# A change to a kernel

A Trainium2 kernel in Tile for eight cores. Each change is traced through the code before it is run; then its result is given, and at the end why.

## The inputs

From the reference program:

~~~python
kernel_name = 'mk_seq_preln_d1_jaxref_r8_ea6a46'
_drawn_inputs = setup_float32
def setup_float32(seed: int=0):
    np.random.seed(seed)
    _w = jnp.asarray
    def _L0_attn_setup():
        import jax, jax.numpy as jnp
        import numpy as np
        NQ, NKV, HD, SW = (32, 8, 64, 64)
        QM = NQ // NKV
        def _rope_tables(L):
            inv_freq = (1.0 / 1024.0) ** jnp.linspace(0.0, 1.0, HD // 4)
            inv_freq = jnp.concatenate([inv_freq, jnp.zeros(HD // 4)])
            theta = jnp.arange(L, dtype=jnp.float32)[:, None] * inv_freq[None, :]
            return (jnp.cos(theta), jnp.sin(theta))
        def _apply_rope(x, cos, sin):
            x1, x2 = jnp.split(x, 2, axis=-1)
            return jnp.concatenate([x1 * cos + x2 * sin, -x1 * sin + x2 * cos], axis=-1)
        key = jax.random.key(0)
        k1, k2, k3 = jax.random.split(key, 3)
        B, L, D = (1, 256, 256)
        x = jax.random.normal(k1, (B, L, D), jnp.float32)
        W_qkv = jax.random.normal(k2, (D, (NQ + 2 * NKV) * HD), jnp.float32) * 0.02
        W_out = jax.random.normal(k3, (NQ * HD, D), jnp.float32) * 0.02
        s = jnp.zeros((1, NKV, QM), jnp.float32)
        return {'x': x, 'W_qkv': W_qkv, 'W_out': W_out, 's': s}
    _L0_attn_in = _L0_attn_setup()
    def _L0_ffn_setup():
        import math
        import jax, jax.numpy as jnp
        import numpy as np
        NUM_EXPERTS = 8
        TOP_K = 2
        CAP_FACTOR = 1.25
        D_MODEL = 256
        D_HIDDEN = 1024
        B, S = (4, 256)
        key = jax.random.key(0)
        ks = jax.random.split(key, 6)
        x = jax.random.normal(ks[0], (B, S, D_MODEL), dtype=jnp.float32)
        gating_w = jax.random.normal(ks[1], (D_MODEL, NUM_EXPERTS), dtype=jnp.float32) * (1.0 / math.sqrt(D_MODEL))
        w1 = jax.random.normal(ks[2], (NUM_EXPERTS, D_MODEL, D_HIDDEN), dtype=jnp.float32) * (1.0 / math.sqrt(D_MODEL))
        b1 = jnp.zeros((NUM_EXPERTS, D_HIDDEN), dtype=jnp.float32)
        w2 = jax.random.normal(ks[3], (NUM_EXPERTS, D_HIDDEN, D_MODEL), dtype=jnp.float32) * (1.0 / math.sqrt(D_HIDDEN))
        b2 = jnp.zeros((NUM_EXPERTS, D_MODEL), dtype=jnp.float32)
        return {'x': x, 'gating_w': gating_w, 'w1': w1, 'b1': b1, 'w2': w2, 'b2': b2}
    _L0_ffn_in = _L0_ffn_setup()
    _d = {'L0_attn_x': _L0_attn_in['x'], 'L0_attn_W_qkv': _L0_attn_in['W_qkv'], 'L0_attn_W_out': _L0_attn_in['W_out'], 'L0_attn_s': _L0_attn_in['s'], 'L0_ffn_gating_w': _L0_ffn_in['gating_w'], 'L0_ffn_w1': _L0_ffn_in['w1'], 'L0_ffn_b1': _L0_ffn_in['b1'], 'L0_ffn_w2': _L0_ffn_in['w2'], 'L0_ffn_b2': _L0_ffn_in['b2']}
    _x0 = _d['L0_attn_x']
    _d['L0_attn_x'] = jax.random.normal(jax.random.fold_in(jax.random.key(0), 1), (4, 512, 256), dtype=_x0.dtype)
    del _x0
    return _d
def setup_float32(seed=0):
    import zlib
    import numpy as np
    out = dict(_drawn_inputs(seed))
    spreads = {'L0_attn_s': (0.0, 0.1), 'L0_ffn_b1': (0.0, 0.1), 'L0_ffn_b2': (0.0, 0.1)}
    factors = {}
    for name, (base, spread) in spreads.items():
        noise = np.random.default_rng([zlib.crc32(name.encode()), seed]).standard_normal(out[name].shape)
        drawn = base * np.exp(spread * noise) if base else spread * noise
        out[name] = jnp.asarray(drawn.astype(out[name].dtype))
    for name, factor in factors.items():
        out[name] = (out[name] * factor).astype(out[name].dtype)
    return out
def setup_inputs():
    return {k: jnp.asarray(v).astype(jnp.bfloat16) for k, v in setup_float32(0).items()}
~~~

## The kernel

This version passes the check below. Parts that the changes do not touch are left out, as marked.

~~~python
from contextlib import ExitStack
import numpy as np
import ml_dtypes
import concourse.tile as tile
import concourse.bass as bass
from concourse import mybir
from concourse.libnrt import PhysicalAddress, get_dma_mask_from_physical, logical_to_physical_core_id
F32 = mybir.dt.float32
BF16 = mybir.dt.bfloat16
I32 = mybir.dt.int32
U32 = mybir.dt.uint32
ALU = mybir.AluOpType
ACT = mybir.ActivationFunctionType
AX = mybir.AxisListType
GROUPS = [list(range(8))]
S = 96
SU = 16
SI = S // SU
NB = 2
SP = NB * SU
EARLY = 1
NT = 2 * NB
S0 = NT * SU
OFF = (0, SI - NT)
CAP = 640.0
def input_shard_spec():
    return {"L0_attn_x": (("core_a", "core_b"), "hbm", None)}
def _shared_consts():
    p = np.arange(128)
    ident = np.eye(128)
    tri = (p[:, None] < p[None, :]).astype(np.float64)
    ones = np.ones((128, 128))
    trim0 = tri - 256.0 * ident
    trim1 = -tri - (257.0 - S) * ident
    i8 = np.broadcast_to(np.arange(8), (128, 8))
    q = np.arange(256)
    m0 = 1.0 - ((q[None, :] >= p[:, None]) & (q[None, :] < p[:, None] + 64))
    iota = np.broadcast_to(np.repeat(np.arange(S) - 256.0, 8), (128, S * 8))
    return np.concatenate([ident, trim0, trim1, ones, m0, i8, iota], axis=1).astype(ml_dtypes.bfloat16)
# ... lines 40 to 57 left out
def bc(ap, dim, n):
    a = ap.unsqueeze(dim)
    shape = list(a.shape)
    shape[dim] = n
    return a.to_broadcast(shape)
def kernel(tc: tile.TileContext, ins: dict, outs: list) -> None:
# ... lines 64 to 69 left out
    V, A, G, PE = nc.vector, nc.scalar, nc.gpsimd, nc.tensor
    sconst = nc.inline_tensor(_shared_consts(), name="sconst")
    cconst = nc.inline_tensor(_core_consts(), name="cconst")
    with ExitStack() as es:
        const = es.enter_context(tc.tile_pool(name="const", bufs=1))
        big = es.enter_context(tc.tile_pool(name="big", bufs=1))
        work = es.enter_context(tc.tile_pool(name="work", bufs=2))
        small = es.enter_context(tc.tile_pool(name="small", bufs=2))
        PS = bass.MemoryType.PSUM
        ps_o = es.enter_context(tc.tile_pool(name="ps_o", bufs=2, space=PS))
        ps_m = es.enter_context(tc.tile_pool(name="ps_m", bufs=2, space=PS))
        scores = es.enter_context(ExitStack())
        ps_s = scores.enter_context(tc.tile_pool(name="ps_s", bufs=2, space=PS))
        A.preload_act_table_set("natural_log_exp_and_others")
        xt = big.tile([128, 2, 256], BF16, name="xt")
        nc.sync.dma_start(out=xt[:], in_=x_flat.rearrange("(t p) d -> p t d", p=128))
        cst = const.tile([128, 776], BF16, name="cst")
# ... lines 87 to 89 left out
        wq = big.tile([128, 2, 3072], BF16, name="wq")
# ... lines 91 to 94 left out
        cc_t = const.tile([128, 200], F32, name="cc_t")
# ... lines 96 to 98 left out
        wo = big.tile([128, 16, 256], BF16, name="wo")
        sink = const.tile([128, 32], BF16, name="sink")
        nc.scalar.dma_start(out=sink[:], in_=s_in.rearrange("o g m -> (o g m)").unsqueeze(0).to_broadcast([128, 32]))
        gwb = const.tile([128, 2, 8], BF16, name="gwb")
        nc.scalar.dma_start(out=gwb[:], in_=gw.rearrange("(k p) e -> p k e", p=128))
        w1s = big.tile([128, 2, 1024], BF16, name="w1s")
        w2s = big.tile([128, 8, 256], BF16, name="w2s")
        b1b = const.tile([128, 8], BF16, name="b1b")
        b2b = const.tile([128, 256], BF16, name="b2b")
        iota = const.tile([128, S * 8], BF16, name="iota")
        def late_loads():
            for t in (wo[:, 0, 0:1], w1s[:, 0, 0:1], w2s[:, 0, 0:1], iota[:, 0:1], b1b[:, 0:1], b2b[:, 0:1]):
                G.tensor_copy(t, kTf[:, 3, 0:1])
            nc.sync.dma_start(out=wo[:], in_=wout.rearrange("(b p) n -> p b n", p=128))
            nc.sync.dma_start(out=iota[:], in_=sconst[:, 776:776 + S * 8])
            nc.sync.dma_start(out=w1s[:], in_=w1[bass.ds(pid, 1), :, :].rearrange("o (k p) h -> p (o k) h", p=128))
            nc.sync.dma_start(out=w2s[:], in_=w2[bass.ds(pid, 1), :, :].rearrange("o (k p) h -> p (o k) h", p=128))
            nc.sync.dma_start(out=b1b[:], in_=b1[bass.ds(pid, 1), :].rearrange("o (k p) -> p (o k)", p=128))
            nc.sync.dma_start(out=b2b[:], in_=b2[bass.ds(pid, 1), :].to_broadcast([128, 256]))
            G.tensor_copy(b1f[:], b1b[:])
        epsc = const.tile([128, 1], F32, name="epsc")
        G.memset(epsc[:], 1e-5)
        warm = const.tile([128, 512], BF16, name="warm")
        G.memset(warm[:], 0.0)
        def rstd_of(mv, n, name, r=None):
            if r is None:
                r = small.tile([128, n], F32, name="rs" + name)
            ln = small.tile([128, n], F32, name="ln" + name)
            A.activation(ln[:], mv[:, :, 1], ACT.Ln, bias=epsc[:])
            A.activation(r[:], ln[:], ACT.Exp, scale=-0.5)
            return r
        def stats(src, mv):
            st = small.tile([128, 6], F32, name="bnst", bufs=4)
            V.bn_stats(st[:], src)
            V.bn_aggr(mv, st[:])
        qTa = big.tile([128, 4, 4, 256], BF16, name="qTa")
        qT = [qTa[:, j, :, :] for j in range(4)]
        kTo, kTf = (big.tile([128, 4, 256], BF16, name="kT" + n) for n in "of")
        vo, vf = (big.tile([128, 2, 8, 65], BF16, name="v" + n) for n in "of")
        aT = big.tile([128, 16, 256], BF16, name="aT")
        xnT = big.tile([128, 2, 256], BF16, name="xnT")
        G.memset(vo[:, :, :, 64:65], 1.0)
        def k_tile(kt):
            return (kTo, kTf)[kt // 2][:, :, (kt % 2) * 128:(kt % 2 + 1) * 128]
        def v_tile(kt):
            return (vo, vf)[kt // 2][:, kt % 2, :, :]
        den_all = big.tile([128, 8, 2, 4], F32, name="den_all")
        esink = const.tile([128, 32], F32, name="esink")
        m3 = const.tile([128, 64], BF16, name="m3")
        cs_v = cc_t[:, 0:128].rearrange("p (t c f j) -> p t c f j", t=2, c=2, f=2)
        def ln_tiles(ts, name):
            mv = small.tile([128, len(ts), 2], F32, name="mv" + name)
            xn = [work.tile([128, 256], BF16, name="xn") for t in ts]
            r = small.tile([128, len(ts)], F32, name="rs" + name)
            ln = small.tile([128, len(ts)], F32, name="ln" + name)
# ... lines 154 to 161 left out
        def ln_transpose(xn):
            for t in range(2):
                pt = ps_m.tile([128, 2, 128], BF16, name="pt", tag="m")
                for k in range(2):
                    PE.transpose(pt[:, k, :], xn[t][:, k * 128:(k + 1) * 128], ident)
                (A.copy if t == 0 else V.tensor_copy)(xnT[:, :, t * 128:(t + 1) * 128], pt[:])
        def project(pp, t, w):
            for k in range(2):
                PE.matmul(pp, lhsT=xnT[:, k, t * 128:(t + 1) * 128], rhs=w(k), start=(k == 0), stop=(k == 1))
        def q_cols(j):
            return lambda k: wq[:, k, j * 512:(j + 1) * 512].rearrange("p (g m d) -> p m g d", g=2, m=4)
        def rope(pp, nh, name, evac=None, eng=V, ts=slice(0, 2), keep=None):
            nt = ts.stop - ts.start
            r = work.tile([128, nt, nh * 64], BF16, name="r" + name)
            t1 = work.tile([128, nt, nh, 2, 16], BF16, name="t1" + name)
            t2 = work.tile([128, nt, nh, 2, 16], BF16, name="t2" + name)
# ... lines 178 to 181 left out
            def rotate():
                src = pp if evac is None else r[:]
                v, rv = view(src), view(r[:])
                cs, sn = cs_v[:, ts, 0, :, :], cs_v[:, ts, 1, :, :]
                eng.tensor_tensor(t1[:], v[:, :, :, :, 0, :], bc(cs, 2, nh), ALU.mult)
                for f in range(2):
                    eng.tensor_tensor(t2[:, :, :, f, :], v[:, :, :, 1 - f, 0, :], bc(sn[:, :, f, :], 2, nh), ALU.mult)
                if evac is None:
                    (keep or eng.tensor_copy)(v16(r[:])[:, :, :, 1, :], v16(src)[:, :, :, 1, :])
                eng.tensor_tensor(rv[:, :, :, :, 0, :], t1[:], t2[:], ALU.add)
                return r
            return rotate
        def heads_T(pt, r, nb):
            for b in range(nb):
                for t in range(2):
                    PE.transpose(pt[:, b, t, :], r[:, t, b * 128:(b + 1) * 128], ident)
        def do_v(t):
            pp = ps_o.tile([128, 512], F32, name="pv", tag="o")
            project(pp[:], t, lambda k: wq[:, k, 2560:3072])
            return lambda: A.copy(vo[:, t, :, 0:64], pp[:].rearrange("p (h d) -> p h d", h=8))
        def q_proj(qt, j, keep=None):
            pp = ps_m.tile([128, 1, 512], F32, name="pp", tag="m")
            project(pp[:, 0, :], qt, q_cols(j))
            return rope(pp[:], 8, "q", ts=slice(qt, qt + 1), keep=keep)
        def q_trans(qt, j, r, between=None):
            pt = ps_m.tile([128, 4, 128], BF16, name="ptq", tag="m")
            for m in range(4):
                PE.transpose(pt[:, m, :], r[:, 0, m * 128:(m + 1) * 128], ident)
            if between is not None:
                between()
            V.tensor_copy(qTa[:, j, :, qt * 128:(qt + 1) * 128], pt[:])
        def score(qt, j, kt, pieces=1):
            sc = ps_s.tile([128, 2, 512], F32, name="sc", tag="sc")
            for g in range(2):
                PE.matmul(sc[:, g, :], lhsT=k_tile(kt)[g * 64:(g + 1) * 64, j, :],
                          rhs=qT[j][g * 64:(g + 1) * 64, :, qt * 128:(qt + 1) * 128], start=True, stop=True)
            pe = work.tile([128, 8, 128], BF16, name="pe%d" % kt)
            src = sc[:].rearrange("p g (m q) -> p (g m) q", m=4)
            for i in range(pieces):
                h = slice(8 // pieces * i, 8 // pieces * (i + 1))
                A.activation(pe[:, h, :], src[:, h, :], ACT.Exp, scale=0.125)
            return pe
        def mask(pe, qt, kt, eng=G):
            if (qt, kt) in ((0, 0), (1, 1)):
                eng.tensor_tensor(pe[:], pe[:], bc(m0[:, 0:128], 1, 8), ALU.mult)
            elif (qt, kt) == (1, 0):
                eng.tensor_tensor(pe[:, :, 0:64], pe[:, :, 0:64], bc(m0[:, 128:192], 1, 8), ALU.mult)
            elif (qt, kt) == (0, 3):
                eng.tensor_tensor(pe[:, :, 0:64], pe[:, :, 0:64], bc(m3[:], 1, 8), ALU.mult)
        acc = big.tile([128, 2, 256], F32, name="acc")
        class Av:
            def __init__(self, n, qt, j, P):
                self.n, self.qt, self.j, self.P, self.at = n, qt, j, P, [None, None]
            def av(self, g):
                j, P = self.j, self.P
                o = ps_o.tile([128, 4, 65], F32, name="o", tag="o")
# ... lines 238 to 244 left out
                rd = small.tile([128, 4], F32, name="rd")
                V.reciprocal(rd[:], den)
                self.at[g] = at = work.tile([128, 4, 64], BF16, name="at", bufs=4)
                V.tensor_tensor(at[:], o[:, :, 0:64], bc(rd[:], 2, 64), ALU.mult)
            def tr(self, copy=V.tensor_copy):
                pa = ps_m.tile([128, 4, 128], BF16, name="pa", tag="m")
                for g in range(2):
                    self.tr_one(pa[:, 2 * g:2 * g + 2, :], g)
                copy(aT[:, 4 * self.j:4 * self.j + 4, self.qt * 128:(self.qt + 1) * 128], pa[:])
            def tr_one(self, pa, g, copy=None):
                for i in range(2):
                    PE.transpose(pa[:, i, :], self.at[g][:, 2 * i:2 * i + 2, :].rearrange("p a d -> p (a d)"), ident)
                if copy is not None:
                    b = 4 * self.j + 2 * g
                    copy(aT[:, b:b + 2, self.qt * 128:(self.qt + 1) * 128], pa)
        def outproj(qt, j):
            y = ps_m.tile([128, 256], F32, name="y", tag="m")
            for i in range(4):
                PE.matmul(y[:], lhsT=aT[:, 4 * j + i, qt * 128:(qt + 1) * 128], rhs=wo[:, 4 * j + i, :],
                          start=(i == 0), stop=(i == 3))
            V.tensor_tensor(acc[:, qt, :], y[:], xt[:, qt, :] if j == 0 else acc[:, qt, :], ALU.add)
        its = [(qt, j) for qt in range(2) for j in range(4)]
        KT = [(0, 1, 2, 3), (0, 1, 3, 2)] + [(0, 3, 1, 2)] * 2 + [(1, 0, 2, 3)] * 4
        identf = const.tile([128, 128], F32, name="identf")
        G.tensor_copy(identf[:], ident)
        gwf = const.tile([128, 2, 8], F32, name="gwf")
        G.tensor_copy(gwf[:], gwb[:])
        i8f = const.tile([128, 8], F32, name="i8f")
        G.tensor_copy(i8f[:], i8)
        onesf = const.tile([128, 128], F32, name="onesf")
        G.memset(onesf[:], 1.0 / 256.0)
        b1f = const.tile([128, 8], F32, name="b1f")
        gc = const.tile([128, 2, 8], F32, name="gc")
        gc2 = const.tile([128, 2, 2, 8], BF16, name="gc2")
        woT = big.tile([128, 2, 8, 128], BF16, name="woT")
        wg = big.tile([128, 8, 2, 8], BF16, name="wg")
        wgf = big.tile([128, 8, 8], F32, name="wgf")
        def gate_centre():
            pg = ps_m.tile([128, 8], F32, name="pg", tag="m")
            for k in range(2):
                PE.matmul(pg[:], lhsT=onesf[:], rhs=gwf[:, k, :], start=(k == 0), stop=(k == 1))
            V.tensor_tensor(gc[:], gwf[:], bc(pg[:], 1, 2), ALU.subtract)
            V.tensor_copy(gc2[:, :, 0, :], gc[:])
            V.tensor_tensor(gc2[:, :, 1, :], gc[:], gc2[:, :, 0, :], ALU.subtract)
        def wo_transpose(h):
            pw_ = ps_m.tile([128, 2, 4, 128], BF16, name="pw_", tag="m")
            for i in range(4):
                for k in range(2):
                    PE.transpose(pw_[:, k, i, :], wo[:, 8 + 4 * h + i, k * 128:(k + 1) * 128], ident)
            V.tensor_copy(woT[:, :, 4 * h:4 * h + 4, :], pw_[:])
        def gate_wo():
            pwg = ps_o.tile([128, 8, 2, 8], F32, name="pwg", tag="o")
            for i in range(8):
                for k in range(2):
                    PE.matmul(pwg[:, i, :, :], lhsT=woT[:, k, i, :], rhs=gc2[:, k, :, :], start=(k == 0), stop=(k == 1))
            V.tensor_copy(wgf[:], pwg[:, :, 1, :])
            V.tensor_tensor(wgf[:], pwg[:, :, 0, :], wgf[:], ALU.add)
            V.tensor_copy(wg[:, :, 0, :], wgf[:])
            V.tensor_tensor(wg[:, :, 1, :], wgf[:], wg[:, :, 0, :], ALU.subtract)
        x2 = acc
        ahl = big.tile([128, 2, 256], BF16, name="ahl")
        x2T = big.tile([128, 2, 256], F32, name="x2T")
        ahT = big.tile([128, 2, 2, 128], BF16, name="ahT")
        lg = big.tile([128, 2, 8], F32, name="lg")
        mx = big.tile([128, 2, 8], F32, name="mx")
        mv2 = big.tile([128, 2, 2], F32, name="mv2")
        rstd2 = big.tile([128, 2], F32, name="rstd2")
        M = big.tile([128, 2, 8], BF16, name="M")
        nb = big.tile([128, 2, 256], BF16, name="nb")
        poss = big.tile([128, 2, 8], BF16, name="poss")
        possf = big.tile([128, 2, 8], F32, name="possf")
        D = [big.tile([128, NT, SU, 8], BF16, name="D%d" % t) for t in range(2)]
        Dp = [big.tile([128, NT, 8, SU], BF16, name="Dp%d" % t) for t in range(2)]
        fx = big.tile([128, 88], F32, name="fx")
        cnt, cnt0 = fx[:, 8:16], fx[:, 80:88]
        fo = big.tile([128, 32], F32, name="fo")
        G.memset(fo[:], 0.0)
        send = [big.tile([128, 8, 2, (1 + h) * SP], BF16, name="send%d" % h) for h in range(2)]
        recv = [big.tile([128, 8, 2, (1 + h) * SP], BF16, name="recv%d" % h) for h in range(2)]
        okr = big.tile([128, 32], F32, name="okr")
        okm = big.tile([128, 1], I32, name="okm")
        ok = big.tile([128, 64], BF16, name="ok")
        okl = big.tile([128, 64], BF16, name="okl")
        fl = big.tile([128, 1], I32, name="fl")
        def x2_transpose(t):
            pn = ps_m.tile([128, 2, 128], F32, name="pn", tag="m")
            for k in range(2):
                PE.transpose(pn[:, k, :], x2[:, t, k * 128:(k + 1) * 128], identf[:])
            V.tensor_copy(x2T[:, :, t * 128:(t + 1) * 128], pn[:])
        def ahl_transpose():
            ph = ps_m.tile([128, 2, 2, 128], BF16, name="pah", tag="m")
            for hl in range(2):
                for k in range(2):
                    PE.transpose(ph[:, hl, k, :], ahl[:, hl, k * 128:(k + 1) * 128], ident)
            A.copy(ahT[:], ph[:])
        def x2_logits(dst, t):
            pl = ps_m.tile([128, 8], F32, name="pl", tag="m")
            for k in range(2):
                PE.matmul(pl[:], lhsT=x2T[:, k, t * 128:(t + 1) * 128], rhs=gc[:, k, :], start=(k == 0), stop=(k == 1))
            V.tensor_copy(dst[:, t, :], pl[:])
        def norm2(t):
            V.tensor_scalar(nb[:, t, :], x2[:, t, :], mv2[:, t, 0:1], rstd2[:, t:t + 1], ALU.subtract, ALU.mult)
        def slots_mm(t, pool=ps_o, tag="o"):
            pos = pool.tile([128, 8], F32, name="pos", tag=tag)
            PE.matmul(pos[:], lhsT=trim[t], rhs=M[:, t, :], start=True, stop=True)
            return pos
        def counts_mm():
            pc = ps_o.tile([128, 80], F32, name="pc", tag="o")
            for t in range(2):
                PE.matmul(pc[:, 0:8], lhsT=ones, rhs=M[:, t, :], start=(t == 0), stop=(t == 1))
            PE.matmul(pc[:, 72:80], lhsT=ones, rhs=M[:, 0, :], start=True, stop=True)
            PE.matmul(pc[:, 8:72], lhsT=ones, rhs=ok[:], start=True, stop=True)
            return pc
        def build_D(t):
            iov = iota[:, OFF[t] * 128:(OFF[t] + NT) * 128].rearrange("p (i u e) -> p i u e", u=SU, e=8)
            V.tensor_tensor(D[t][:], iov, bc(bc(poss[:, t, :], 1, SU), 1, NT), ALU.is_equal)
        allr = [[big.tile([128, 4, 256], BF16, name="allr%d_%d" % (f, t)) for t in range(2)] for f in range(2)]
        def warm_up(n, pool=ps_s, tag="sc"):
            pw = pool.tile([128, 512], F32, name="pw", tag=tag)
            for i in range(n):
                PE.matmul(pw[:], lhsT=warm[:, 0:128], rhs=warm[:], start=True, stop=True)
        def hop(src, dst):
            ps, pd = (logical_to_physical_core_id(c, node, trn_type="TRN2") for c in (src, dst))
            return get_dma_mask_from_physical(ps, pd), PhysicalAddress.from_phys(pd)
# ... lines 369 to 382 left out
        C = [big.tile([128, NT, 128], BF16, name="C%d" % t) for t in range(2)]
        hT = [[big.tile([128, NB, 8, SU], BF16, name="hT%d_%d" % (h, k)) for k in range(8)] for h in range(3)]
        ysend = [big.tile([128, NB, 256], BF16, name="ysend%d" % h) for h in range(3)]
        yrecv = [big.tile([128, NB, 256], BF16, name="yrecv%d" % h) for h in range(3)]
        fin = [big.tile([128, 256], BF16, name="fin%d" % t) for t in range(2)]
        wT = [big.tile([128, 128], BF16, name="wT%d" % t) for t in range(2)]
        wvx = [big.tile([128, 8, SU], BF16, name="wvx%d" % t) for t in range(2)]
        def ffn_in_mm(h, hk, ph):
            u0 = max(h - 1, 0) * SP
            for dt in range(2):
                PE.matmul(ph, lhsT=w1s[:, dt, hk * 128:(hk + 1) * 128],
                          rhs=recv[min(h, 1)][:, :, dt, u0:u0 + SP], start=(dt == 0), stop=(dt == 1))
        def ffn_in_out(h, hk, ph, eng):
            src = ph.rearrange("p (r i u) -> p i r u", r=8, u=SU)
            if eng is A:
                A.activation(hT[h][hk][:], src, ACT.Relu, bias=b1f[:, hk:hk + 1])
            else:
                V.tensor_scalar(hT[h][hk][:], src, b1f[:, hk:hk + 1], 0.0, ALU.add, ALU.max)
        def ffn_in(h, hk, eng=None):
            ph = ps_f.tile([128, NB * 128], F32, name="ph", tag="f")
            ffn_in_mm(h, hk, ph[:])
            ffn_in_out(h, hk, ph[:], eng or (A, V)[hk % 2])
        def ffn_out(h, i):
            py = ps_o.tile([128, 256], F32, name="py", tag="o")
            for hk in range(8):
                PE.matmul(py[:], lhsT=hT[h][hk][:, i, :, :].rearrange("p r u -> p (r u)"), rhs=w2s[:, hk, :],
                          start=(hk == 0), stop=(hk == 7))
            V.tensor_tensor(ysend[h][:, i, :], py[:], b2b[:], ALU.add)
# ... lines 411 to 413 left out
        with tc.manual_schedule(engines={mybir.EngineType.PE}):
            with tc.manual_schedule(engines={mybir.EngineType.DVE, mybir.EngineType.Activation, mybir.EngineType.Pool}):
# ... lines 416 to 419 left out
                pk0 = ps_m.tile([128, 2, 128], F32, name="pk0", tag="m")
# ... lines 421 to 425 left out
                pkr = ps_s.tile([128, 2, 512], F32, name="pkr", tag="sc")
# ... lines 427 to 430 left out
                ptk = ps_m.tile([128, 2, 128], BF16, name="ptk", tag="m")
# ... lines 432 to 436 left out
                P = [None] * 4
# ... lines 438 to 442 left out
                ptr = ps_o.tile([128, 3, 2, 128], BF16, name="ptr", tag="o")
# ... lines 444 to 455 left out
            for n, (qt, j) in list(enumerate(its))[1:]:
                P = [None] * 4
                for idx, kt in enumerate(KT[n]):
                    P[kt] = score(qt, j, kt, 2 if n == 7 and idx == 3 else 1)
                    mask(P[kt], qt, kt, V if n == 7 and idx == 0 else G)
                    if idx == 0:
# ... lines 462 to 467 left out
                        if n == 6:
# ... lines 469 to 475 left out
                            rok = small.tile([128, 1], F32, name="rok")
                            V.tensor_reduce(rok[:], okr[:], AX.X, ALU.min)
                            V.tensor_scalar(okm[:], rok[:], -1.0, None, ALU.mult)
                        if n == 7:
                            pb0 = ps_m.tile([128, 2, NB * 128], F32, name="pb0", tag="m")
# ... lines 481 to 527 left out
            y3 = ps_s.tile([128, 2, 512], F32, name="y3", tag="sc")
            def y3_add(blocks, start=False, stop=False):
                for i, b in enumerate(blocks):
                    PE.matmul(y3[:, 0, 0:256], lhsT=aT[:, b, 128:256], rhs=wo[:, b, :],
                              start=start and i == 0, stop=stop and i == len(blocks) - 1)
            avs[6].tr(A.copy)
            dv = den_all[:].rearrange("p n g m -> p (n g m)")
            with tc.manual_schedule(engines={mybir.EngineType.DVE, mybir.EngineType.Activation}):
# ... lines 536 to 542 left out
                sts = small.tile([128, 6], F32, name="bnst", bufs=4)
                plw = ps_m.tile([128, 8], F32, name="plw", tag="m")
                def logits_add(blocks, start=False, stop=False):
                    for i, b in enumerate(blocks):
                        for hl in range(2):
                            PE.matmul(plw[:], lhsT=aT[:, b, 128:256], rhs=wg[:, b - 8, hl, :],
                                      start=start and i == 0 and hl == 0, stop=stop and i == len(blocks) - 1 and hl == 1)
                logits_add(range(8, 12), start=True)
                y3_add(range(8, 12), start=True)
                for g in range(2):
                    pa = (ps_m, ps_o)[g].tile([128, 2, 128], BF16, name="pa", tag="mo"[g])
# ... lines 554 to 565 left out
                pos = slots_mm(1)
                pc = counts_mm()
                phe = ps_s.tile([128, 2, 512], F32, name="phe", tag="sc")
                for hk in range(EARLY):
                    ffn_in_mm(0, hk, phe[:, hk, 0:NB * 128])
                warm_up(3, ps_m, "m")
                A.copy(fx[:, 8:88], pc[:])
                V.bn_stats(sts[:], y3[:, 0, 0:256])
                A.copy(acc[:, 1, :], y3[:, 0, 0:256])
                V.tensor_copy(poss[:, 1, :], pos[:])
                V.bn_aggr(mv2[:, 1, :], sts[:])
                G.tensor_scalar(fx[:, 0:8], cnt, S + 0.5, 8192.0, ALU.is_ge, ALU.mult)
                rstd_of(mv2[:, 1:2, :], 1, "e", rstd2[:, 1:2])
                with nc.allow_low_precision("a sum of small whole numbers"):
                    V.tensor_reduce(fl[:], fx[:, 0:80], AX.X, ALU.add)
# ... lines 581 to 583 left out
                for hk in range(EARLY):
                    ffn_in_out(0, hk, phe[:, hk, 0:NB * 128], A)
                safe = nc.values_load(fl[0:1, 0:1], min_val=-8192, max_val=1 << 17,
                                      skip_runtime_bounds_check_because="a sum of 0/1 flags")
        with tc.If(safe > 512 - 8192), tc.tile_pool(name="fb", bufs=1) as fb:
            neg = [fb.tile([128, 512], F32, name="neg%d" % t) for t in range(2)]
            m3p = fb.tile([128, 128], BF16, name="m3p")
# ... lines 591 to 594 left out
            for t, kt, src in ((0, 0, m0[:, 0:128]), (1, 0, m0[:, 128:256]), (1, 1, m0[:, 0:128]), (0, 3, m3p[:])):
                pm = ps_m.tile([128, 128], BF16, name="pm", tag="m")
# ... lines 597 to 600 left out
            kc = fb.tile([128, 512], BF16, name="kc")
            vc = fb.tile([128, 4, 2, 64], BF16, name="vc")
            sj = fb.tile([128, 2, 4], F32, name="sj")
            qj = fb.tile([128, 4, 256], BF16, name="qj")
            woj = fb.tile([128, 4, 256], BF16, name="woj")
            atj = fb.tile([128, 2, 2, 4, 64], BF16, name="atj")
            aTj = fb.tile([128, 4, 256], BF16, name="aTj")
            qc = fb.tile([128, 256], BF16, name="qc")
            one = lambda ap: ap.rearrange("p o c -> p (o c)")
            with tc.For_i(0, 4, 1) as j:
# ... lines 611 to 618 left out
                with tc.For_i(0, 4, 1) as m:
                    A.copy(qc[:], one(qj[:, bass.ds(m, 1), :]))
                    for qt in range(2):
                        for g in range(2):
                            sp = ps_s.tile([128, 512], F32, name="sp", tag="sc")
                            PE.matmul(sp[:], lhsT=qc[g * 64:(g + 1) * 64, qt * 128:(qt + 1) * 128],
                                      rhs=kc[g * 64:(g + 1) * 64, :], start=True, stop=True)
                            sm = fb.tile([128, 512], F32, name="sm", bufs=2)
                            V.tensor_tensor(sm[:], sp[:], neg[qt][:], ALU.add)
                            ng = fb.tile([128, 1], F32, name="ng", bufs=2)
# ... lines 629 to 632 left out
                            pf_ = fb.tile([128, 512], BF16, name="pf_", bufs=2)
                            dn_ = fb.tile([128, 2], F32, name="dn_", bufs=2)
                            A.activation(pf_[:], sm[:], ACT.Exp, bias=ng[:], scale=0.125, accum_out=dn_[:, 0:1])
                            A.activation(dn_[:, 1:2], sh, ACT.Exp, bias=ng[:])
                            rf_ = fb.tile([128, 1], F32, name="rf_", bufs=2)
                            V.tensor_tensor(rf_[:], dn_[:, 0:1], dn_[:, 1:2], ALU.add)
                            V.reciprocal(rf_[:], rf_[:])
                            pp_ = ps_m.tile([128, 4, 128], BF16, name="pp_", tag="m")
                            for kt in range(4):
                                PE.transpose(pp_[:, kt, :], pf_[:, kt * 128:(kt + 1) * 128], ident)
                            pT = fb.tile([128, 4, 128], BF16, name="pT", bufs=2)
                            V.tensor_copy(pT[:], pp_[:])
                            of = ps_o.tile([128, 64], F32, name="of", tag="o")
# ... lines 646 to 648 left out
                paj = ps_m.tile([128, 4, 2, 128], BF16, name="paj", tag="m")
# ... lines 650 to 653 left out
                yj = ps_m.tile([128, 2, 256], F32, name="yj", tag="m")
# ... lines 655 to 658 left out
            ix = fb.tile([128, 2, 8], U32, name="ix")
            ixf = fb.tile([128, 2, 8], F32, name="ixf")
            o1 = fb.tile([128, 2, 8], F32, name="o1")
            o2 = fb.tile([128, 2, 8], F32, name="o2")
# ... lines 663 to 672 left out
            for t in range(2):
                pos = slots_mm(t)
                V.tensor_copy(poss[:, t, :], pos[:])
                A.copy(possf[:, t, :], pos[:])
            pc = counts_mm()
            A.copy(fx[:, 8:88], pc[:])
            V.tensor_tensor(o1[:, 0, :], cnt0, possf[:, 1, :], ALU.subtract)
            V.scalar_tensor_tensor(poss[:, 1, :], o1[:, 0, :], 257.0, poss[:, 1, :], ALU.is_lt, ALU.mult)
# ... lines 681 to 685 left out
            G.memset(Dp[0][:], 0.0)
            G.memset(fo[:, 24:32], 1.0)
        scores.close()
        ps_f = es.enter_context(tc.tile_pool(name="ps_f", bufs=4, space=PS))
        rcnt = big.tile([128, 8, 8], F32, name="rcnt")
        with tc.manual_schedule(engines=E3):
            flo = big.tile([128, 1], I32, name="flo")
            DT = [big.tile([128, NT, 128], BF16, name="DT%d" % t) for t in range(2)]
            ngm = big.tile([128, 2], F32, name="ngm")
            V.scalar_tensor_tensor(ngm[:], mx[:, :, 0], -1.0, rstd2[:], ALU.mult, ALU.mult)
            ex = big.tile([128, 2, 8], F32, name="ex")
            z = big.tile([128, 2], F32, name="z")
            for t in range(2):
                A.activation(ex[:, t, :], lg[:, t, :], ACT.Exp, bias=ngm[:, t:t + 1], scale=rstd2[:, t:t + 1], accum_out=z[:, t:t + 1])
            pbs = [ps_f.tile([128, NT * 128], F32, name="pb", tag="f") for dt in range(2)]
            for dt in range(2):
                PE.matmul(pbs[dt][:], lhsT=nb[:, 1, dt * 128:(dt + 1) * 128],
                          rhs=D[1][:].rearrange("p i u e -> p (i u e)"), start=True, stop=False)
                PE.matmul(pbs[dt][:, 0:NB * 128], lhsT=nb[:, 0, dt * 128:(dt + 1) * 128],
                          rhs=D[0][:, NB:, :, :].rearrange("p i u e -> p (i u e)"), start=False, stop=True)
            for dt in range(2):
                (V.tensor_copy if dt == 0 else A.copy)(
                    send[1][:, :, dt, :].rearrange("p e (i u) -> p e i u", u=SU),
                    pbs[dt][:].rearrange("p (i u e) -> p e i u", i=NT, e=8))
            V.tensor_scalar(fo[:, 0:8], cnt, S + 0.5, None, ALU.is_ge)
            V.tensor_scalar(fo[:, 8:16], cnt0, S0 + 0.5, None, ALU.is_ge)
            V.scalar_tensor_tensor(fo[:, 16:24], cnt, -S0 - 0.5, cnt0, ALU.add, ALU.is_ge)
            with nc.allow_low_precision("a sum of small whole numbers"):
                V.tensor_reduce(flo[:], fo[:], AX.X, ALU.add)
            with tc.collective(replica_groups=GROUPS, shared_outs=[recv[1][:], rcnt[:]], sems=2) as cc:
                i1 = cc.remote_dma_broadcast_einops(rcnt[:], cnt, remote_sem=cc.sems[1], repeat="R p f -> S p R f")
                i0 = cc.remote_dma_broadcast_einops(recv[1][:], send[1][:], remote_sem=cc.sems[0],
                                                    rearrange="R P S d F -> S P R d F")
                cc.wait_inc(cc.sems[1], i1, acquire=[rcnt[:]])
                cc.wait_inc(cc.sems[0], i0, acquire=[recv[1][:]])
            ffn_in(0, 1, A)
            ffn_in(0, 2, A)
            ffn_in(0, 3, V)
            ffn_in(0, 4, A)
            V.tensor_tensor(ex[:], ex[:], M[:], ALU.mult)
            ffn_in(0, 5, V)
            dn = big.tile([128, 2], F32, name="dn")
            V.tensor_reduce(dn[:], ex[:], AX.X, ALU.add)
            V.scalar_tensor_tensor(dn[:], z[:], 1e-8, dn[:], ALU.mult, ALU.add)
            ffn_in(0, 6, A)
            V.reciprocal(dn[:], dn[:])
            ffn_in(0, 7, A)
            Wt = big.tile([128, 2, 8], F32, name="Wt")
            V.tensor_tensor(Wt[:], ex[:], bc(dn[:], 2, 8), ALU.mult)
            A.copy(Dp[1][:], D[1][:].rearrange("p i u e -> p i e u"))
            qs = big.tile([128, 2, 8], F32, name="qs")
# ... lines 737 to 742 left out
        prior = big.tile([128, 8, 8], F32, name="prior")
        base = big.tile([128, 8], F32, name="base")
        gp = big.tile([128, 2, 8], F32, name="gp")
        wv = big.tile([128, 2, 8], BF16, name="wv")
        wx = big.tile([128, 2, 8], F32, name="wx")
        def combine_pairs():
            V.tensor_tensor(prior[:], rcnt[:], bc(cc_t[:, 192:200], 2, 8), ALU.mult)
            V.tensor_reduce(base[:], prior[:].rearrange("p r e -> p e r"), AX.X, ALU.add)
            V.tensor_tensor(gp[:], qs[:], bc(base[:], 1, 2), ALU.add)
            V.scalar_tensor_tensor(wv[:], gp[:], CAP + 257.0 - S, Wt[:], ALU.is_lt, ALU.mult)
# ... lines 753 to 767 left out
        def combine_weights(t):
            pwt = ps_m.tile([128, 128], BF16, name="pwt", tag="m")
            PE.transpose(pwt[:], wvx[t][:].rearrange("p e u -> p (e u)"), ident)
            A.copy(wT[t][:], pwt[:])
            G.tensor_tensor(C[t][:], DT[t][:], bc(wT[t][:], 1, NT), ALU.mult)
        def combine(pf, t, h):
            for i in range(NB):
                PE.matmul(pf[:], lhsT=C[t][:, (h - t) * NB + i, :], rhs=yrecv[h][:, i, :],
                          start=(h == t and i == 0), stop=(h == t + 1 and i == NB - 1))
            if h == t + 1:
                V.tensor_tensor(fin[t][:], pf[:], x2[:, t, :], ALU.add)
        with tc.If(over > 0, preferred_fallthrough_block=False), tc.tile_pool(name="ob", bufs=1) as ob:
            combine_pairs()
            ov0, ov1 = (ob.tile([128, 8], F32, name="ov%d" % i) for i in range(2))
# ... lines 782 to 786 left out
            nbT = ob.tile([128, 2, 256], BF16, name="nbT")
            for t in range(2):
                for k in range(2):
                    pt_ = ps_m.tile([128, 128], BF16, name="pt_", tag="m")
                    PE.transpose(pt_[:], nb[:, t, k * 128:(k + 1) * 128], ident)
                    V.tensor_copy(nbT[:, k, t * 128:(t + 1) * 128], pt_[:])
            with tc.For_i(0, 8, 1) as e:
                w1e = ob.tile([128, 2, 1024], BF16, name="w1e")
                nc.sync.dma_start(out=w1e[:], in_=w1[bass.ds(e, 1), :, :].rearrange("o (k p) h -> p (o k) h", p=128))
                w2e = ob.tile([128, 8, 256], BF16, name="w2e")
                nc.sync.dma_start(out=w2e[:], in_=w2[bass.ds(e, 1), :, :].rearrange("o (k p) h -> p (o k) h", p=128))
                b1e = ob.tile([128, 8], BF16, name="b1e")
                nc.sync.dma_start(out=b1e[:], in_=b1[bass.ds(e, 1), :].rearrange("o (k p) -> p (o k)", p=128))
                b2e = ob.tile([128, 256], BF16, name="b2e")
                nc.sync.dma_start(out=b2e[:], in_=b2[bass.ds(e, 1), :].to_broadcast([128, 256]))
                b1ef = ob.tile([128, 8], F32, name="b1ef")
                V.tensor_copy(b1ef[:], b1e[:])
                he = ob.tile([128, 8, 256], BF16, name="he")
                for hk in range(8):
                    pe_ = ps_f.tile([128, 256], F32, name="pe_", tag="f")
# ... lines 807 to 810 left out
                for t in range(2):
                    po_ = ps_o.tile([128, 256], F32, name="po_", tag="o")
# ... lines 813 to 815 left out
                    ye = ob.tile([128, 256], F32, name="ye")
# ... lines 817 to 819 left out
        def y_back(cc, h, sem):
            return cc.remote_dma_broadcast_einops(yrecv[h][:], ysend[h][:], remote_sem=sem,
                                                  rearrange="R (S u) i f -> S (R u) i f", sizes={"u": SU})
        def y_trip(h):
            with tc.collective(replica_groups=GROUPS, shared_outs=[yrecv[h][:]], sems=1) as cc:
                inc = y_back(cc, h, cc.sems[0])
                cc.wait_inc(cc.sems[0], inc, acquire=[yrecv[h][:]])
        with tc.manual_schedule(engines=E3):
# ... lines 828 to 831 left out
            for hk in range(8):
                ffn_in(1, hk)
                if hk in (2, 6):
                    t = hk // 4
                    pcm = ps_m.tile([128, NT, 128], BF16, name="pcm", tag="m")
# ... lines 837 to 843 left out
            for hk in range(8):
                ffn_in(2, hk)
            pf0 = ps_m.tile([128, 256], F32, name="pf", tag="m")
            combine(pf0, 0, 0)
            pf1 = ps_m.tile([128, 256], F32, name="pf", tag="m")
# ... lines 849 to 853 left out
            zt = small.tile([128, 1], F32, name="zt")
# ... lines 855 to 870 left out
~~~

## The check

Each version is built for the chip and then run in the instruction-level simulator with its race detector on. The run must end, and the outputs must be finite and agree with the reference within bounds. A version can fail by a data race, a semaphore race, a deadlock, NaN or inf, wrong values, a read of memory that it has not written, or a refusal by the build. The simulator fills memory that was never written with NaN and refuses most reads of bytes that still belong to an earlier tile. Tile gives a tile its slot at its first write; tiles of one tag take their slots in the order in which the code first writes them, while other ready work may be reordered; a deadlock over slots is found when the kernel is built.

## Change 1, to the kernel above

~~~diff
--- before.py
+++ after.py
@@ -18,7 +18,7 @@
 SI = S // SU
 NB = 2
 SP = NB * SU
-EARLY = 1
+EARLY = 6
 NT = 2 * NB
 S0 = NT * SU
 OFF = (0, SI - NT)
@@ -78,8 +78,7 @@
         PS = bass.MemoryType.PSUM
         ps_o = es.enter_context(tc.tile_pool(name="ps_o", bufs=2, space=PS))
         ps_m = es.enter_context(tc.tile_pool(name="ps_m", bufs=2, space=PS))
-        scores = es.enter_context(ExitStack())
-        ps_s = scores.enter_context(tc.tile_pool(name="ps_s", bufs=2, space=PS))
+        ps_s = es.enter_context(tc.tile_pool(name="ps_s", bufs=2, space=PS))
         A.preload_act_table_set("natural_log_exp_and_others")
         xt = big.tile([128, 2, 256], BF16, name="xt")
         nc.sync.dma_start(out=xt[:], in_=x_flat.rearrange("(t p) d -> p t d", p=128))
@@ -315,8 +314,8 @@
         possf = big.tile([128, 2, 8], F32, name="possf")
         D = [big.tile([128, NT, SU, 8], BF16, name="D%d" % t) for t in range(2)]
         Dp = [big.tile([128, NT, 8, SU], BF16, name="Dp%d" % t) for t in range(2)]
-        fx = big.tile([128, 88], F32, name="fx")
-        cnt, cnt0 = fx[:, 8:16], fx[:, 80:88]
+        fx = big.tile([128, 80], F32, name="fx")
+        cnt, cnt0 = fx[:, 0:8], fx[:, 72:80]
         fo = big.tile([128, 32], F32, name="fo")
         G.memset(fo[:], 0.0)
         send = [big.tile([128, 8, 2, (1 + h) * SP], BF16, name="send%d" % h) for h in range(2)]
@@ -348,6 +347,10 @@
             pos = pool.tile([128, 8], F32, name="pos", tag=tag)
             PE.matmul(pos[:], lhsT=trim[t], rhs=M[:, t, :], start=True, stop=True)
             return pos
+        def second_slots(pos, first):
+            left = small.tile([128, 8], F32, name="left")
+            V.tensor_tensor(left[:], first, pos, ALU.subtract)
+            V.scalar_tensor_tensor(poss[:, 1, :], left[:], 257.0, pos, ALU.is_lt, ALU.mult)
         def counts_mm():
             pc = ps_o.tile([128, 80], F32, name="pc", tag="o")
             for t in range(2):
@@ -398,10 +401,11 @@
                 A.activation(hT[h][hk][:], src, ACT.Relu, bias=b1f[:, hk:hk + 1])
             else:
                 V.tensor_scalar(hT[h][hk][:], src, b1f[:, hk:hk + 1], 0.0, ALU.add, ALU.max)
-        def ffn_in(h, hk, eng=None):
-            ph = ps_f.tile([128, NB * 128], F32, name="ph", tag="f")
-            ffn_in_mm(h, hk, ph[:])
-            ffn_in_out(h, hk, ph[:], eng or (A, V)[hk % 2])
+        def ffn_in(h, hk):
+            ph = ps_s.tile([128, 2, 512], F32, name="ph", tag="sc")
+            for i in range(2):
+                ffn_in_mm(h, hk + i, ph[:, i, 0:NB * 128])
+                ffn_in_out(h, hk + i, ph[:, i, 0:NB * 128], (A, V)[i])
         def ffn_out(h, i):
             py = ps_o.tile([128, 256], F32, name="py", tag="o")
             for hk in range(8):
@@ -565,24 +569,22 @@
                 A.copy(lg[:, 1, :], plw[:])
                 pos = slots_mm(1)
                 pc = counts_mm()
-                phe = ps_s.tile([128, 2, 512], F32, name="phe", tag="sc")
+                phe = ps_s.tile([128, 4, 256], F32, name="phe", tag="sc")
+                early = [phe[:, hk, 0:NB * 128] for hk in range(4)] + [y3[:, 1, i * 256:i * 256 + NB * 128] for i in range(2)]
                 for hk in range(EARLY):
-                    ffn_in_mm(0, hk, phe[:, hk, 0:NB * 128])
-                warm_up(3, ps_m, "m")
-                A.copy(fx[:, 8:88], pc[:])
+                    ffn_in_mm(0, hk, early[hk])
+                A.copy(fx[:], pc[:])
                 V.bn_stats(sts[:], y3[:, 0, 0:256])
                 A.copy(acc[:, 1, :], y3[:, 0, 0:256])
-                V.tensor_copy(poss[:, 1, :], pos[:])
+                with nc.allow_low_precision("a sum of small whole numbers"):
+                    V.tensor_reduce(fl[:], pc[:, 0:72], AX.X, ALU.add)
+                second_slots(pos[:], pc[:, 72:80])
                 V.bn_aggr(mv2[:, 1, :], sts[:])
-                G.tensor_scalar(fx[:, 0:8], cnt, S + 0.5, 8192.0, ALU.is_ge, ALU.mult)
                 rstd_of(mv2[:, 1:2, :], 1, "e", rstd2[:, 1:2])
-                with nc.allow_low_precision("a sum of small whole numbers"):
-                    V.tensor_reduce(fl[:], fx[:, 0:80], AX.X, ALU.add)
                 build_D(1)
                 A.copy(possf[:, 1, :], pos[:])
                 norm2(1)
-                for hk in range(EARLY):
-                    ffn_in_out(0, hk, phe[:, hk, 0:NB * 128], A)
+                ffn_in_out(0, 0, early[0], A)
                 safe = nc.values_load(fl[0:1, 0:1], min_val=-8192, max_val=1 << 17,
                                       skip_runtime_bounds_check_because="a sum of 0/1 flags")
         with tc.If(safe > 512 - 8192), tc.tile_pool(name="fb", bufs=1) as fb:
@@ -620,7 +622,7 @@
                     A.copy(qc[:], one(qj[:, bass.ds(m, 1), :]))
                     for qt in range(2):
                         for g in range(2):
-                            sp = ps_s.tile([128, 512], F32, name="sp", tag="sc")
+                            sp = ps_m.tile([128, 512], F32, name="sp", tag="m")
                             PE.matmul(sp[:], lhsT=qc[g * 64:(g + 1) * 64, qt * 128:(qt + 1) * 128],
                                       rhs=kc[g * 64:(g + 1) * 64, :], start=True, stop=True)
                             sm = fb.tile([128, 512], F32, name="sm", bufs=2)
@@ -672,12 +674,10 @@
             V.tensor_tensor(M[:], o1[:], o2[:], ALU.add)
             for t in range(2):
                 pos = slots_mm(t)
-                V.tensor_copy(poss[:, t, :], pos[:])
-                A.copy(possf[:, t, :], pos[:])
+                V.tensor_copy(possf[:, t, :], pos[:])
             pc = counts_mm()
-            A.copy(fx[:, 8:88], pc[:])
-            V.tensor_tensor(o1[:, 0, :], cnt0, possf[:, 1, :], ALU.subtract)
-            V.scalar_tensor_tensor(poss[:, 1, :], o1[:, 0, :], 257.0, poss[:, 1, :], ALU.is_lt, ALU.mult)
+            A.copy(fx[:], pc[:])
+            second_slots(possf[:, 1, :], cnt0)
             rstd_of(mv2, 2, "d", rstd2)
             for t in range(2):
                 norm2(t)
@@ -685,51 +685,52 @@
             G.memset(D[0][:], 0.0)
             G.memset(Dp[0][:], 0.0)
             G.memset(fo[:, 24:32], 1.0)
-        scores.close()
-        ps_f = es.enter_context(tc.tile_pool(name="ps_f", bufs=4, space=PS))
-        rcnt = big.tile([128, 8, 8], F32, name="rcnt")
         with tc.manual_schedule(engines=E3):
             flo = big.tile([128, 1], I32, name="flo")
             DT = [big.tile([128, NT, 128], BF16, name="DT%d" % t) for t in range(2)]
+            pbs = [ps_m.tile([128, NT * 128], F32, name="pb", tag="m") for dt in range(2)]
+            for dt in range(2):
+                PE.matmul(pbs[dt][:], lhsT=nb[:, 1, dt * 128:(dt + 1) * 128],
+                          rhs=D[1][:].rearrange("p i u e -> p (i u e)"), start=True, stop=False)
+                PE.matmul(pbs[dt][:, 0:NB * 128], lhsT=nb[:, 0, dt * 128:(dt + 1) * 128],
+                          rhs=D[0][:, NB:, :, :].rearrange("p i u e -> p (i u e)"), start=False, stop=True)
+            pho = ps_o.tile([128, 2, 256], F32, name="pho", tag="o")
+            for i in range(2):
+                ffn_in_mm(0, EARLY + i, pho[:, i, 0:NB * 128])
+            warm_up(3, ps_o, "o")
+            ffn_in_out(0, 1, early[1], V)
+            ffn_in_out(0, 2, early[2], A)
+            ffn_in_out(0, 4, early[4], A)
+            for dt in range(2):
+                (V.tensor_copy if dt == 0 else A.copy)(
+                    send[1][:, :, dt, :].rearrange("p e (i u) -> p e i u", u=SU),
+                    pbs[dt][:].rearrange("p (i u e) -> p e i u", i=NT, e=8))
+            ffn_in_out(0, 3, early[3], V)
+            ffn_in_out(0, 5, early[5], A)
+            ffn_in_out(0, 6, pho[:, 0, 0:NB * 128], V)
+            ffn_in_out(0, 7, pho[:, 1, 0:NB * 128], A)
+            V.tensor_scalar(fo[:, 0:8], cnt, S + 0.5, None, ALU.is_ge)
+            V.tensor_scalar(fo[:, 8:16], cnt0, S0 + 0.5, None, ALU.is_ge)
+            V.scalar_tensor_tensor(fo[:, 16:24], cnt, -S0 - 0.5, cnt0, ALU.add, ALU.is_ge)
+            with nc.allow_low_precision("a sum of small whole numbers"):
+                V.tensor_reduce(flo[:], fo[:], AX.X, ALU.add)
             ngm = big.tile([128, 2], F32, name="ngm")
             V.scalar_tensor_tensor(ngm[:], mx[:, :, 0], -1.0, rstd2[:], ALU.mult, ALU.mult)
             ex = big.tile([128, 2, 8], F32, name="ex")
             z = big.tile([128, 2], F32, name="z")
             for t in range(2):
                 A.activation(ex[:, t, :], lg[:, t, :], ACT.Exp, bias=ngm[:, t:t + 1], scale=rstd2[:, t:t + 1], accum_out=z[:, t:t + 1])
-            pbs = [ps_f.tile([128, NT * 128], F32, name="pb", tag="f") for dt in range(2)]
-            for dt in range(2):
-                PE.matmul(pbs[dt][:], lhsT=nb[:, 1, dt * 128:(dt + 1) * 128],
-                          rhs=D[1][:].rearrange("p i u e -> p (i u e)"), start=True, stop=False)
-                PE.matmul(pbs[dt][:, 0:NB * 128], lhsT=nb[:, 0, dt * 128:(dt + 1) * 128],
-                          rhs=D[0][:, NB:, :, :].rearrange("p i u e -> p (i u e)"), start=False, stop=True)
-            for dt in range(2):
-                (V.tensor_copy if dt == 0 else A.copy)(
-                    send[1][:, :, dt, :].rearrange("p e (i u) -> p e i u", u=SU),
-                    pbs[dt][:].rearrange("p (i u e) -> p e i u", i=NT, e=8))
-            V.tensor_scalar(fo[:, 0:8], cnt, S + 0.5, None, ALU.is_ge)
-            V.tensor_scalar(fo[:, 8:16], cnt0, S0 + 0.5, None, ALU.is_ge)
-            V.scalar_tensor_tensor(fo[:, 16:24], cnt, -S0 - 0.5, cnt0, ALU.add, ALU.is_ge)
-            with nc.allow_low_precision("a sum of small whole numbers"):
-                V.tensor_reduce(flo[:], fo[:], AX.X, ALU.add)
             with tc.collective(replica_groups=GROUPS, shared_outs=[recv[1][:], rcnt[:]], sems=2) as cc:
                 i1 = cc.remote_dma_broadcast_einops(rcnt[:], cnt, remote_sem=cc.sems[1], repeat="R p f -> S p R f")
                 i0 = cc.remote_dma_broadcast_einops(recv[1][:], send[1][:], remote_sem=cc.sems[0],
                                                     rearrange="R P S d F -> S P R d F")
                 cc.wait_inc(cc.sems[1], i1, acquire=[rcnt[:]])
                 cc.wait_inc(cc.sems[0], i0, acquire=[recv[1][:]])
-            ffn_in(0, 1, A)
-            ffn_in(0, 2, A)
-            ffn_in(0, 3, V)
-            ffn_in(0, 4, A)
             V.tensor_tensor(ex[:], ex[:], M[:], ALU.mult)
-            ffn_in(0, 5, V)
             dn = big.tile([128, 2], F32, name="dn")
             V.tensor_reduce(dn[:], ex[:], AX.X, ALU.add)
             V.scalar_tensor_tensor(dn[:], z[:], 1e-8, dn[:], ALU.mult, ALU.add)
-            ffn_in(0, 6, A)
             V.reciprocal(dn[:], dn[:])
-            ffn_in(0, 7, A)
             Wt = big.tile([128, 2, 8], F32, name="Wt")
             V.tensor_tensor(Wt[:], ex[:], bc(dn[:], 2, 8), ALU.mult)
             A.copy(Dp[1][:], D[1][:].rearrange("p i u e -> p i e u"))
@@ -803,7 +804,7 @@
                 V.tensor_copy(b1ef[:], b1e[:])
                 he = ob.tile([128, 8, 256], BF16, name="he")
                 for hk in range(8):
-                    pe_ = ps_f.tile([128, 256], F32, name="pe_", tag="f")
+                    pe_ = ps_s.tile([128, 256], F32, name="pe_", tag="sc")
                     for k in range(2):
                         PE.matmul(pe_[:], lhsT=w1e[:, k, hk * 128:(hk + 1) * 128], rhs=nbT[:, k, :],
                                   start=(k == 0), stop=(k == 1))
@@ -829,9 +830,9 @@
             for t in range(2):
                 G.tensor_copy(wvx[t][:], bc(wv[:, t, :], 2, SU))
             y_trip(0)
-            for hk in range(8):
+            for hk in range(0, 8, 2):
                 ffn_in(1, hk)
-                if hk in (2, 6):
+                if hk in (2, 4):
                     t = hk // 4
                     pcm = ps_m.tile([128, NT, 128], BF16, name="pcm", tag="m")
                     for i in range(NT):
@@ -841,7 +842,7 @@
                 ffn_out(1, i)
                 combine_weights(i)
             y_trip(1)
-            for hk in range(8):
+            for hk in range(0, 8, 2):
                 ffn_in(2, hk)
             pf0 = ps_m.tile([128, 256], F32, name="pf", tag="m")
             combine(pf0, 0, 0)
~~~

### Trace

1. The diff, in order.
 - `EARLY` goes from 1 to 6.
 - `ps_s` (tag "sc", 2 slots) is entered on `es`; the `scores` stack goes.
 - `fx` shrinks from 88 to 80 columns; `cnt` and `cnt0` become columns 0:8 and 72:80.
 - `second_slots` is added: a small tile `left` and two VectorE instructions.
 - `ffn_in` takes a `[128, 2, 512]` "sc" tile and does two `hk` per call.
 - The tail of the router: `phe` becomes `[128, 4, 256]`, two early pieces go to `y3[:, 1, :]`, the GpSimd flag instruction and `warm_up(3, ps_m, "m")` go, and `fl` is reduced straight from `pc`.
 - The fallback: `sp` moves to `ps_m`, and `poss[:, 1, :]` comes from `second_slots`.
 - After the fallback: `scores.close()`, `ps_f` and `rcnt = big.tile(...)` are deleted; `pbs` goes to "m", `pho` and a warm-up to "o"; the first-trip ffn lines are reordered.
 - `pe_` goes to "sc"; the trips over `hk` step by 2.

2. PSUM space. "sc" has 2 slots of 4 KiB, so 4 banks; "o" and "m" have 2 one-bank slots each. That makes 4 + 2 + 2 = 8 banks, all of them. The old `ps_f` took 4 banks after `scores.close()` gave back 4, and no printed line still names `ps_f`: `ph`, `pe_` and `pbs` are all redirected. The space fits exactly.

3. Early pieces and indices. `early` has 4 pieces of `phe` at 1 KiB spacing and 2 pieces of `y3`'s second bank, so `early[0..5]` exists for `EARLY = 6`. `pho` takes `hk` = 6 and 7. Evacuations: 0 before the If, then 1, 2, 4, 3, 5, 6, 7; each of `hT[0][0..7]` is written once. Do two groups in one bank clear each other's bits? In `ffn_in_mm` both matmuls of a piece (dt = 0, 1) are issued before the next piece's `start=True`. The Trainium skill's PSUM page says `first_mm` clears bits over the bank and not data, so a finished piece keeps its sums. `y3[:, 0, 0:256]` lies in the other bank from pieces 4 and 5, and its group has ended. These close.

4. Slots of "sc" over the If. `y3` and `phe` hold both slots until pieces 1 to 5 are evacuated after the If. Would the fallback's `sp` have waited for a slot that only later code frees? It now asks for `ps_m` tag "m", whose earlier tiles are done. After the If, `pbs` takes both "m" slots, `pho` one "o" slot, `pw` the other; `pos` and `pc` have had their last reads before. The first "sc" tile afterwards is `pe_` or `ph` of `ffn_in(1, 0)`, behind the evacuations. No cycle shows in the printed lines.

5. The pair loops. `ffn_in(1, hk)` runs for hk = 0, 2, 4, 6 and covers hk and hk + 1, up to 7. `if hk in (2, 4)` gives t = 0 and t = 1, as 2 and 6 did. Both `DT` halves are still prepared.

6. The flag word. Formerly `fl` summed `fx[:, 0:80]`: 8 overflow flags of 8192, 8 counts and 64 `ok` sums. Now it sums `pc[:, 0:72]`: the counts and the `ok` sums. The threshold `512 - 8192` still matches two picks for each of 256 tokens. A count above 96 no longer takes the fallback, but `fo[:, 0:8]` compares `cnt` with `S + 0.5` and feeds `flo`. The reading of `over` is in lines left out, so it is not guessed at. `fx` and its two views agree: `pc` columns 0:8 and 72:80.

7. Operands of `second_slots(pos[:], pc[:, 72:80])`. The first instruction is
 `V.tensor_tensor(left[:], first, pos, ALU.subtract)`
 with `first` = `pc[:, 72:80]` and `pos` = `pos[:]`. Both tiles come from `ps_o`, so both tensor inputs lie in PSUM. The skill's PSUM page allows a VectorE instruction at most one tensor input from PSUM and says a second is read as zeros without an error. By contrast `gate_wo` first copies one half of `pwg` to `wgf` before adding the other. Effect if it ran with zeros: `left` = `cnt0`, which is at most 128 and so below 257; `poss[:, 1, :]` = `pos`, which is what the former `tensor_copy` gave. With true subtraction and a selected token, `left` = cnt0 + rank + 161, below 257 exactly while cnt0 + rank < 96. The two differ only on overflow. The operand pair breaks a hardware rule; the values need not differ on these inputs. In the fallback the arguments are `possf` and `cnt0`, both in SBUF, so that call is legal.

8. The deleted `rcnt`. Removed line: `rcnt = big.tile([128, 8, 8], F32, name="rcnt")`. Is it allocated again under that name? The hunk's added lines are `pbs`, `pho`, the warm-up, evacuations and `fo`/`flo` lines; none binds `rcnt`. The later hunks change only `pe_`, the loop steps and the condition `if hk in (2, 4)`, and the earlier ones bind `left`, `early`, `phe`. The hunk lengths (51 old, 52 new) count out to the printed lines, so no addition is missing from it.
 Readers that stay, as unchanged lines:
 `with tc.collective(replica_groups=GROUPS, shared_outs=[recv[1][:], rcnt[:]], sems=2) as cc:`
 `i1 = cc.remote_dma_broadcast_einops(rcnt[:], cnt, ...)`
 `V.tensor_tensor(prior[:], rcnt[:], ...)`.
 The first is executed unconditionally while the kernel is traced, so the name has no binding there and the tracing ends with a Python error. Only an earlier binding in a left-out, unchanged line could save it; the printed version's sole visible binding is the deleted one, right before its uses.

9. Remaining places. `tensor_reduce` of fp32 PSUM into the int32 `fl` has one PSUM input and keeps its low-precision permit. VectorE and ScalarE both read `pc`'s bank; Tile orders a same-bank pair within a tensor. `poss[:, 0, :]` is no longer rewritten in the fallback, where `D[0]` is zeroed anyway.

10. Weighing. The missing `rcnt` is met first, on every schedule, while the kernel is built. The two-PSUM-input subtract of step 7 is traced even earlier and breaks an operand rule; if the builder checks it, that refusal comes first, and it is the same class. No race or slot cycle turned up. The forecast is a kernel that does not get through the build.

Verdict before the run: the build refuses it (chance of passing: 6 in 100).

### Result

The version was refused by the build.

~~~text
AssertionError: tensor_tensor: in0 and in1 cannot both be in PSUM; an instruction reads at most one non-scalar input from PSUM (copy one to SBUF first)
~~~

## Trying a fix

Step 7 found this fault: the message's `in0` is `pc[:, 72:80]` and `in1` is `pos[:]` in the `left` subtract. The SBUF view `cnt0`, already filled from `pc`, can supply `in0`. Step 8's unbound `rcnt` would stop the build next, so its tile returns too.

~~~diff
--- before.py
+++ after.py
@@ -579,5 +579,5 @@
                 with nc.allow_low_precision("a sum of small whole numbers"):
                     V.tensor_reduce(fl[:], pc[:, 0:72], AX.X, ALU.add)
-                second_slots(pos[:], pc[:, 72:80])
+                second_slots(pos[:], cnt0)
                 V.bn_aggr(mv2[:, 1, :], sts[:])
                 rstd_of(mv2[:, 1:2, :], 1, "e", rstd2[:, 1:2])
@@ -686,4 +686,5 @@
             G.memset(Dp[0][:], 0.0)
             G.memset(fo[:, 24:32], 1.0)
+        rcnt = big.tile([128, 8, 8], F32, name="rcnt")
         with tc.manual_schedule(engines=E3):
             flo = big.tile([128, 1], I32, name="flo")
~~~

`A.copy(fx[:], pc[:])` precedes the call, so `cnt0` holds the same counts and each instruction of `second_slots` reads only `pos` from PSUM. `rcnt` takes 256 bytes per partition, as before the change. VectorE waits for ScalarE's copy, which waits for nothing later on VectorE. The main risk is a fault further on, such as a slot cycle through the eight full PSUM banks in left-out lines. The patch more likely passes than not. Chance of passing: 77 in 100.

The patched version passed the check.

The run confirms that with `cnt0` as `in0` the build accepts the call and that the patched version passes the whole check; it was not run on a chip. It cures the fault. The direct read of `pc[:, 72:80]` goes, so the subtract now depends on ScalarE's copy into `fx`, and the rest of the change stays. The `rcnt` line went in with the same patch, so no run shows by itself that it was needed. No further place to mend shows in the printed lines.

## Why change 1 failed

The case turns on one rule, from the Trainium skill's PSUM page: a VectorE instruction takes at most one tensor input from PSUM. Before the change the router tail only copied `pos`, and the fallback's subtraction read `cnt0` and `possf`, both in SBUF. The deleted `rcnt` line falls under a second rule, Python's own: a name must be bound before the lines that read it are traced.

On a chip. The build refuses this version, so no program exists and nothing reaches a chip.

The trace in hindsight. The forecast was right: the build refused the version. Step 7 found the deciding operand pair, and step 10 noted that it is traced before `rcnt`, yet the ranking was wrong: "The missing `rcnt` is met first" is false, since the tail's `second_slots` call precedes the collective that reads `rcnt[:]`. Step 10 left open whether the builder checks the pair; the message settles that it does. The `rcnt` fault of step 8 was never reached. The patched version puts the line back and passes, which agrees with step 8 without testing it alone. Step 6 rightly left the reading of `over` open, since its lines are left out. The patched version keeps the "sc", "m" and "o" layout, which bears out what steps 2 to 4 found.

To carry over. When a change skips a copy and feeds matmul results straight into a VectorE instruction with two tensor inputs, look up the pool of each tensor input at every call: at most one may be in PSUM, and pointer scalars do not count. For each deleted tile line, search the lines that stay for its name.
